# A change to a kernel

A Trainium2 kernel in raw Bass. Each change is traced through the code before it is run; then its result is given, and at the end why.

## The inputs

From the reference program:

~~~python
kernel_name = 'mk_sandwich_d1_jaxref_r4_55cc02'
~~~

The reference program's inputs, by name, type and shape:

~~~text
L0_attn_query: float32 [2, 2048, 256]
L0_attn_key_param: float32 [1, 32, 256]
L0_attn_Wq: float32 [256, 256]
L0_attn_bq: float32 [256]
L0_attn_Wk: float32 [256, 256]
L0_attn_bk: float32 [256]
L0_attn_Wv: float32 [256, 256]
L0_attn_bv: float32 [256]
L0_attn_Wo: float32 [256, 256]
L0_attn_bo: float32 [256]
L0_ffn_slot_query: float32 [1, 16, 256]
L0_ffn_d_Wq: float32 [256, 256]
L0_ffn_d_Wk: float32 [256, 256]
L0_ffn_d_Wv: float32 [256, 256]
L0_ffn_d_Wo: float32 [256, 256]
L0_ffn_d_bq: float32 [256]
L0_ffn_d_bk: float32 [256]
L0_ffn_d_bv: float32 [256]
L0_ffn_d_bo: float32 [256]
L0_ffn_c_Wq: float32 [256, 256]
L0_ffn_c_Wk: float32 [256, 256]
L0_ffn_c_Wv: float32 [256, 256]
L0_ffn_c_Wo: float32 [256, 256]
L0_ffn_c_bq: float32 [256]
L0_ffn_c_bk: float32 [256]
L0_ffn_c_bv: float32 [256]
L0_ffn_c_bo: float32 [256]
L0_ffn_e_ln_g: float32 [16, 256]
L0_ffn_e_ln_b: float32 [16, 256]
L0_ffn_e_W1: float32 [16, 256, 1024]
L0_ffn_e_b1: float32 [16, 1024]
L0_ffn_e_Wg: float32 [16, 256, 1024]
L0_ffn_e_bg: float32 [16, 1024]
L0_ffn_e_W2: float32 [16, 1024, 256]
L0_ffn_e_b2: float32 [16, 256]
~~~

## The kernel

This version passes the check below. Parts that the changes do not touch are left out, as marked.

~~~python
from contextlib import ExitStack
import concourse.bass as bass
from concourse import mybir
ALU = mybir.AluOpType
ACT = mybir.ActivationFunctionType
F32 = mybir.dt.float32
BF16 = mybir.dt.bfloat16
I32 = mybir.dt.int32
AX_X = mybir.AxisListType.X
P = 128
D = 256
C = D // P
NB, L = 2, 2048
NH, DH = 16, 16
NS = 32
NE, FF = 16, 1024
# ... lines 17 to 19 left out
NG = NB * L // GT
GB = L // GT
KT = L // P
HR = TG * NH
# ... lines 24 to 28 left out
def build(nc, A, out):
    with ExitStack() as ctx:
# ... lines 31 to 41 left out
        yn = work[:, 4096:8192].rearrange("p (t d) -> p t d", d=D)
# ... lines 43 to 50 left out
        sq = sb("sq", [NE, D])
# ... lines 52 to 65 left out
        ident = sb("ident", [P, P])
        mask = sb("mask", [P, 8])
        masks = sb("masks", [P, 8])
        sel = sb("sel", [P, NE])
# ... lines 70 to 77 left out
        bcol = miscT[:, 128:146].rearrange("p (v m) -> p v m", m=2)
        ABQ, ABK, ABV, DBQ, DBK, DBV, CBQ, CBK, CBV = range(9)
# ... lines 80 to 103 left out
        tauf = sb("tauf", [P, HR])
# ... lines 105 to 116 left out
        nmax = sb("nmax", [P, 2])
        ssum = sb("ssum", [P, 2])
        rsum = sb("rsum", [P, 2])
# ... lines 120 to 126 stand in the diff
        hid = yT[0:NE, 1, 256:512]
        lng = xin[0:NE, 0, :]
        lnb = xin[0:NE, 1, :]
# ... lines 130 to 133 left out
        hT = sb("hT", [P, 2, NE])
# ... lines 135 to 138 left out
        slotT = sb("slotT", [P, C, NB, NE])
        hidT = sb("hidT", [P, C, NB, NE])
# ... lines 141 to 177 left out
        pe_part = sem("pe_part")
        dve_part = sem("dve_part")
# ... lines 180 to 197 left out
        tau_ready = sem("tau_ready")
        lowered = sem("lowered")
# ... lines 200 to 211 left out
        s_sb = sem("s_sb")
# ... lines 213 to 215 left out
        pT_sb = sem("pT_sb")
        g_ps = sem("g_ps")
        slots = sem("slots")
# ... lines 219 to 252 left out
        bT = bank[0:2]; bZ = bank[2:4]; bA = bank[4:6]
        psH = bank[6][:, 0:D]
        psO = bank[7][:, 0:D]
# ... lines 256 to 265 stand in the diff
        def biases(names):
            return [(brow[2 * v:2 * v + 2, :], A[name].rearrange("(m p) -> m p", p=P), w_in) for v, name in names]
        def weight(w, name, form, s):
# ... lines 269 to 273 left out
        first_by_scalar = [(sq[:, :], A['L0_ffn_slot_query'][0], w_in), (b2, A['L0_ffn_e_b2'], w_in)] + biases(rows_of[6:]) + [
            (bo3[:, a, :], A[name].rearrange("(o d) -> o d", o=1).broadcast_to([3, D]), bo_in)
# ... lines 276 to 282 left out
        def _(sp):
            def load(i, b):
                sp.dma_start(xin[:, :, :], xs[:, b, bass.ds(i * TG - b * KT, TG), :]).then_inc(xin_in, 16)
            load(0, 0)
            for dst, src, s in first_by_sync:
                sp.dma_start(dst, src).then_inc(s, 16)
            def next_load(i, b):
                sp.wait_ge(y_ready, i * TG)
# ... lines 291 to 293 left out
            sp.dma_start(x[:, :, :], xt).then_inc(x_in, 16)
# ... lines 295 to 297 left out
            sp.wait_ge(settled, NB)
            for dst, src in ((lng, A['L0_ffn_e_ln_g']), (lnb, A['L0_ffn_e_ln_b']),
# ... lines 300 to 304 left out
                sp.dma_start(dst, src).then_inc(w_in2, 16)
            def expert(e, q, k):
                dst = ring[q][:, k, :]
                if k == 2:
                    dst = dst.rearrange("p (j d) -> p j d", j=J)
                if k < 2:
                    src = A[('L0_ffn_e_W1', 'L0_ffn_e_Wg')[k]].rearrange("e (p c) f -> p e (c f)", c=C)[:, e, :]
                else:
                    src = A['L0_ffn_e_W2'].rearrange("e (j p) d -> p e j d", j=J)[:, e, :, :]
                sp.dma_start(dst, src).then_inc(e_in[q][k], 16)
            sp.wait_ge(a_ps, KT)
            for k in range(2):
                expert(0, 0, k)
            sp.wait_ge(a_ps, 2 * KT)
            for w, name, form in ((cWq, 'L0_ffn_c_Wq', "(p c) n -> p c n"), (cWk, 'L0_ffn_c_Wk', "(p c) n -> p c n"),
                                  (cWv, 'L0_ffn_c_Wv', "(p c) n -> p c n"), (cWo, 'L0_ffn_c_Wo', "(c p) n -> p c n")):
                sp.dma_start(w, A[name].rearrange(form, c=C)).then_inc(w_in3, 16)
            for k in range(3):
# ... lines 323 to 330 stand in the diff
                    if k < 2:
                        sp.wait_ge(up_ps, it * 6 + (2 * (q - 3) + k + 1))
                    else:
                        sp.wait_ge(down_ps, it * 3 + (q - 2))
                    expert(it * 3 + q, q, k)
            with sp.Fori(1, NE // EB) as it:
# ... lines 337 to 340 left out
            def store(j, q):
                sp.wait_ge(c_out, j + 1)
                sp.dma_start(ot[:, bass.ds(j * TG, TG), :], co[:, q, :, :]).then_inc(stored[q], 16)
# ... lines 344 to 346 left out
            sp.wait_ge(stored[0], 16 * NG // 2)
            sp.wait_ge(stored[1], 16 * NG // 2)
        @block.gpsimd
        def _(pool):
            pool.memset(ident[:, :], 0.0).then_inc(consts, 1)
            pool.memset(mask[:, :], 1.0).then_inc(consts, 1)
# ... lines 353 to 364 left out
            pool.affine_select(out=mask[:, :], in_=mask[:, :], compare_op=ALU.is_ge, fill=0.0, base=0,
                               pattern=[[-DH, 8]], channel_multiplier=1).then_inc(consts, 1)
            pool.wait_ge(consts, n + 2)
            pool.affine_select(out=mask[:, :], in_=mask[:, :], compare_op=ALU.is_ge, fill=0.0, base=DH - 1,
                               pattern=[[DH, 8]], channel_multiplier=-1).then_inc(consts, 1)
            pool.wait_ge(consts, n + 3)
            pool.tensor_scalar(masks[:, :], mask[:, :], SCALE, None, ALU.mult).then_inc(consts, 1)
# ... lines 372 to 379 left out
            def roots(k, i):
                if k == 2 and not (isinstance(i, int) and i == 0):
                    hold(yn_ready, i * TG)
                hold(mean[k], i * TG + TG)
                pool.tensor_scalar(veps[:, k, :], mv[:, k, :, 1], EPS, None, ALU.add).then_inc(vare[k], 1)
                pool.tensor_scalar(shift[:, k, :], mv[:, k, :, 0], -1.0, None, ALU.mult).then_inc(vare[k], 1)
                pool.wait_ge(vare[k], i * 2 + 2)
                pool.tensor_tensor(rstd[:, k, :], veps[:, k, :], mhalf[:, :], ALU.pow).then_inc(root[k], 1)
                pool.wait_ge(root[k], i + 1)
                pool.tensor_tensor(shift[:, k, :], shift[:, k, :], rstd[:, k, :], ALU.mult).then_inc(rst[k], 1)
            def values(g):
                b = g // GB
                for t in range(TG):
                    if g > 0:
                        pool.wait_ge(h_ps, g * TG + (t + 1 - TG))
                    pool.tensor_tensor(bdh[:, t, :, :].rearrange("p a (j e) -> p (a j) e", e=DH),
                                       vrep[:, g * TG + t - b * NH, :].unsqueeze(1).broadcast_to([P, 16, DH]),
                                       jmask[:, :, :].rearrange("p a j -> p (a j)").unsqueeze(2).broadcast_to([P, 16, DH]),
                                       ALU.mult).then_inc(bd_ready, 1)
            def lower(i, b):
                pool.wait_ge(tau_ready, i + 1)
                z3 = scr[b][:, :, bass.ds(i * TG - b * KT, TG), :]
                pool.tensor_tensor(z3, z3, tauf[:, :].rearrange("p (h t) -> p h t", h=NH).unsqueeze(3)
                                   .broadcast_to([P, NH, TG, NS]), ALU.subtract).then_inc(lowered, 1)
            def slot_root(b):
                pool.wait_ge(smean, 2 * b + 2)
                pool.tensor_scalar(sveps[:, :], smv[:, 1:2], EPS, None, ALU.add).then_inc(srst, 1)
                pool.wait_ge(srst, 2 * b + 1)
# ... lines 408 to 416 stand in the diff
                values(g)
                if g > 0:
                    roots(1, g - 1)
                if i + 2 < NG:
# ... lines 421 to 427 stand in the diff
                roots(1, g - 1)
                roots(2, g - 1)
            slot_root(0)
            slot_root(1)
            def lay_by(it, q, first=False):
                if not first:
                    pool.wait_ge(up_ps, it * 6 + 2 * (q - 2))
                pool.tensor_copy(hcol[:, q, :, 0:NB], hidT[:, :, :, bass.ds(it * 3 + q, 1)].rearrange("p c b o -> p c (b o)"))\
                    .then_inc(hcol_ready, 1)
            pool.wait_ge(dve_part, PREP + 2 * MS)
# ... lines 438 to 451 left out
            def out_roots(j):
                hold(c_mean, j * TG + TG)
                pool.tensor_scalar(veps[:, 0, :], mv[:, 0, :, 1], EPS, None, ALU.add).then_inc(c_vare, 1)
                pool.tensor_scalar(shift[:, 0, :], mv[:, 0, :, 0], -1.0, None, ALU.mult).then_inc(c_vare, 1)
# ... lines 456 to 458 left out
                pool.tensor_tensor(shift[:, 0, :], shift[:, 0, :], rstd[:, 0, :], ALU.mult).then_inc(c_rst, 1)
# ... lines 460 to 477 left out
        def _(act):
# ... lines 479 to 494 left out
            def put_scores(i, b, tiles):
                for t in tiles:
                    act.wait_ge(z_ps, i * TG + (t + 1))
                    act.activation(scr[b][:, :, bass.ds(i * TG + (t - b * KT), 1), :].rearrange("p h o s -> p (h o) s"),
                                   bZ[t % 2][:, :].rearrange("p (h s) -> p h s", h=NH), ACT.Copy).then_inc(z_sb, 1)
# ... lines 500 to 502 left out
            def signs(i, b):
                act.wait_ge(lowered, i + 1)
                act.activation(above[:, :].rearrange("p (h t s) -> p h t s", h=NH, t=TG),
                               scr[b][:, :, bass.ds(i * TG - b * KT, TG), :], ACT.Sign, bias=tiny[:, 0:1],
                               accum_out=ahead[:, bass.ds(i, 1)]).then_inc(signed, 1)
            def put_heads(g, steps=range(TG + 2)):
                for t in steps:
                    n = g * TG + t
                    if t < TG:
                        act.wait_ge(a_ps, n + 1)
                        if n >= 2:
                            act.wait_ge(h_ps, n - 1)
                        act.activation(aT[:, t % 2, :], bA[t % 2][:, :], ACT.Relu).then_inc(a_sb, 1)
                    if 1 <= t < TG + 1:
                        act.wait_ge(h_ps, n)
                        if n >= 3:
                            act.wait_ge(o_ps, n - 2)
                        act.activation(hoT[:, n % 2, :, :].rearrange("p m n -> p (m n)"), psH, ACT.Copy).then_inc(h_sb, 1)
                    if t >= 2:
                        act.wait_ge(o_ps, n - 1)
                        if t == 2 and g >= 2:
                            act.wait_ge(x_new, g - 1)
                        act.activation(o[:, g % 2, t - 2, :], psO, ACT.Copy).then_inc(o_sb, 1)
            def norm_o(g):
                act.wait_ge(rst[1], g + 1)
                for t in range(TG):
                    scaled(1, t, o[:, g % 2, t, :], o[:, g % 2, t, :]).then_inc(o_norm, 1)
            def second_norm(g):
                act.wait_ge(rst[2], g + 1)
                if g == GB:
                    act.wait_ge(g_ps, KT // 2)
                for t in range(TG):
                    scaled(2, t, yn[:, (g % GB) * TG + t, :], x[:, g * TG + t, :]).then_inc(yn_ready, 1)
            def put_norm(g):
                b, at = g // GB, (g % GB) * GT
                act.wait_ge(ynT_ps, g + 1)
                for c in range(C):
                    act.activation(ynT[:, b, c, at:at + GT], bT[c][:, :], ACT.Copy).then_inc(ynT_sb, 1)
                for m in range(2):
                    act.wait_ge(s_ps, g * 2 + (m + 1))
                    act.activation(s_all[:, m, at:at + GT], bA[m][:, :], ACT.Identity,
                                   bias=dconst[:, m:m + 1]).then_inc(s_sb, 1)
            def exponentials(b):
                for m in range(2):
                    act.wait_ge(maxed, NMX * (b + 1))
                    act.activation(s_all[:, m, :], s_all[:, m, :], ACT.Exp, bias=nmax[:, m:m + 1],
                                   accum_out=ssum[:, m:m + 1]).then_inc(exped, 1)
            def put_probabilities(b):
                for k in range(KT // 2):
                    n = b * (KT // 2) + k
                    act.wait_ge(pT_ps, n + 1)
                    if n >= 2:
                        act.wait_ge(g_ps, n - 1)
                    act.activation(pT[:, k % 2, :], bA[k % 2][:, :], ACT.Copy).then_inc(pT_sb, 1)
# ... lines 557 to 571 left out
            for i in range(GB - 2, NG):
# ... lines 573 to 576 left out
                if g >= 0:
                    put_heads(g, range(1, 2))
                if g > 0:
                    norm_o(g - 1)
                if g >= 0:
                    put_heads(g, range(2, 3))
# ... lines 583 to 585 left out
                    norm_y(i + 2)
                if g > 0:
                    second_norm(g - 1)
                if g >= 0:
# ... lines 590 to 613 stand in the diff
                act.wait_ge(pred, e + 1)
                act.activation(gate, pre, ACT.Silu).then_inc(silued, 1)
            def exps(j, q):
                act.wait_ge(c_sub, j * 2 + 2)
# ... lines 618 to 651 left out
        def _(pe):
# ... lines 653 to 660 left out
            def scores_of(i, tiles):
                pe.wait_ge(yT_sb, i * 2 + 2)
                for t in tiles:
# ... lines 664 to 666 left out
                    pe.matmul(bZ[t % 2][:, :], ones3[:, :], zb3[:, :], start=True, stop=False)
                    for c in range(C):
                        mm = pe.matmul(bZ[t % 2][:, :], yT[:, c, t * P:(t + 1) * P], Wz[:, c, :],
                                       start=False, stop=(c == C - 1))
                    mm.then_inc(z_ps, 1)
            def heads_of(g, steps=range(TG + 2)):
# ... lines 673 to 679 stand in the diff
                    if t < TG:
                        if n >= 2:
                            pe.wait_ge(a_sb, n - 1)
                        for k in range(4):
                            mm = pe.transpose(bA[t % 2][:, k * P:(k + 1) * P], w[:, n - b * NH, k * P:(k + 1) * P], ident[:, :])
                        mm.then_inc(a_ps, 1)
                    if 1 <= t < TG + 1:
                        pe.wait_ge(a_sb, n)
                        pe.wait_ge(bd_ready, n)
                        if n >= 2:
                            pe.wait_ge(h_sb, n - 1)
                        for m in range(2):
                            for half in range(2):
                                mm = pe.matmul(psH[:, m * P:(m + 1) * P], bdh[:, t - 1, half, :],
                                               aT[:, (t - 1) % 2, (2 * m + half) * P:(2 * m + half + 1) * P],
                                               start=(half == 0), stop=(half == 1))
                        mm.then_inc(h_ps, 1)
                    if t >= 2:
                        pe.wait_ge(h_sb, n - 1)
                        if n >= 3:
                            pe.wait_ge(o_sb, n - 2)
                        pe.matmul(psO, ones3[:, :], ab3[:, 0:D], start=True, stop=False)
                        for m in range(2):
                            mm = pe.matmul(psO, hoT[:, (n - 1) % 2, m, :], aWo[:, m, :], start=False, stop=(m == 1))
                        mm.then_inc(o_ps, 1)
            def norm_of(g):
                b, gb = g // GB, g % GB
                pe.wait_ge(yn_ready, (g + 1) * TG)
                if g == 0:
                    pe.wait_ge(yT_sb, 2 * NG)
                else:
                    pe.wait_ge(ynT_sb, 2 * g)
                for t in range(TG):
                    for c in range(C):
                        mm = pe.transpose(bT[c][:, t * P:(t + 1) * P], yn[:, gb * TG + t, c::C], ident[:, :])
                mm.then_inc(ynT_ps, 1)
                pe.wait_ge(ynT_sb, 2 * (g + 1))
                for m in range(2):
                    if g > 0:
                        pe.wait_ge(s_sb, 2 * g)
                    for c in range(C):
                        mm = pe.matmul(bA[m][:, :], Wd[:, c, m * P:(m + 1) * P], ynT[:, b, c, gb * GT:(gb + 1) * GT],
                                       start=(c == 0), stop=(c == C - 1))
                    mm.then_inc(s_ps, 1)
            def sums(b):
                pe.wait_ge(s_sb, 2 * GB * (b + 1))
                pe.wait_ge(exped, 2 * b + 2)
                for k in range(KT // 2 + 1):
                    if k < KT // 2:
                        n = b * (KT // 2) + k
                        if n >= 2:
                            pe.wait_ge(pT_sb, n - 1)
                        for u in range(2):
                            for m in range(2):
                                mm = pe.transpose(bA[k % 2][:, (u * 2 + m) * P:(u * 2 + m + 1) * P],
                                                  s_all[:, m, (2 * k + u) * P:(2 * k + u + 1) * P], ident[:, :])
                        mm.then_inc(pT_ps, 1)
                    if k >= 1:
# ... lines 738 to 768 stand in the diff
            for c in range(C):
                pe.transpose(bank[7][:, c * NS:(c + 1) * NS], kp[:, c::C], ident[0:NS, 0:NS])
                pe.transpose(bank[7][:, 64 + c * NE:64 + (c + 1) * NE], sq[:, c::C], ident[0:NE, 0:NE])
                pe.transpose(bank[7][:, 96 + c * NE:96 + (c + 1) * NE], b2[:, c::C], ident[0:NE, 0:NE])
            pe.transpose(bank[7][:, 128:146], brow, ident[0:18, 0:18]).then_inc(pe_part, 1)
            def turn_weight(w, bk):
                for m in range(2):
                    for c in range(C):
                        mm = pe.transpose(bank[bk][:, (m * 2 + c) * P:(m * 2 + c + 1) * P], w[:, c, m * P:(m + 1) * P],
                                          ident[:, :])
                mm.then_inc(pe_part, 1)
            turn_weight(aWq, 5)
            pe.wait_ge(dve_part, M_MISC)
# ... lines 782 to 785 left out
            mm.then_inc(pe_part, 1)
            turn_y(0)
            pe.wait_ge(dve_part, M_KQ)
# ... lines 789 to 792 left out
            mm.then_inc(pe_part, 1)
            for m in range(2):
                mm = pe.matmul(bank[6][0:3, m * 256:(m + 1) * 256], bq3[:, 0, m, :], bdK[:, m, :, :], start=True, stop=True)
            mm.then_inc(pe_part, 1)
            pe.wait_ge(dve_part, M_ZB)
# ... lines 798 to 804 left out
            mm.then_inc(pe_part, 1)
            for m in range(2):
                pe.matmul(bank[6][:, 0:D], aKT4[:, m, :], aWv[:, m, :], start=(m == 0), stop=False)
            pe.matmul(bank[6][:, 0:D], ones1, bvrow, start=False, stop=True).then_inc(pe_part, 1)
            turn_y(1)
            scores_of(0, range(2, TG))
            pe.wait_ge(dve_part, M_DQ)
# ... lines 812 to 817 left out
            mm.then_inc(pe_part, 1)
            scores_of(1, range(2))
            for i in range(NG):
                g = i - GB
                if g == 0:
                    pe.wait_ge(dve_part, PREP)
                if g >= 0:
                    heads_of(g, range(3))
                if i + 1 < NG:
                    scores_of(i + 1, range(2, TG))
                if g >= 0:
                    heads_of(g, range(3, TG + 2))
                if i + 2 < NG:
                    turn_y(i + 2)
                if g > 0:
                    norm_of(g - 1)
                if i + 2 < NG:
                    scores_of(i + 2, range(2))
            heads_of(4)
            norm_of(3)
# ... lines 838 to 857 stand in the diff
                for c in range(C):
                    mm = pe.transpose(bank[6][:, (m * 2 + c) * P:(m * 2 + c + 1) * P], cWq[:, c, m * P:(m + 1) * P], ident[:, :])
            for g, rows_ in ((0, b1), (1, bg)):
                mm = pe.transpose(bank[7][:, g * P:(g + 1) * P], rows_, ident[:, :])
            mm.then_inc(pe_part, 1)
            pe.wait_ge(dve_part, PREP + 2 * MS)
# ... lines 864 to 896 left out
            def expert(h, k, first=False, last=False, recent=True):
                e, q, n = h * 3 + k, k % 3, (k + 1) % 3
                if not last:
                    grow(e + 1, h + (k + 1) // 3, n, 0, recent)
                turn_up(e, q)
                if not first:
                    turn_down(e - 1, first=recent is False and k == 1)
                if not last:
                    grow(e + 1, h + (k + 1) // 3, n, 1, recent)
                shrink(e, h + k // 3, q)
# ... lines 907 to 923 left out
            mm.then_inc(pe_part, 1)
            pe.wait_ge(dve_part, CS + 1)
# ... lines 926 to 935 left out
            mm.then_inc(pe_part, 1)
            pe.wait_ge(dve_part, CS + 2)
# ... lines 938 to 979 left out
        def _(v):
# ... lines 981 to 1021 left out
            v.wait_ge(pe_part, M_MISC)
            v.tensor_copy(miscT[:, :], bank[7][:, 0:146]).then_inc(dve_part, 1)
            v.wait_ge(pe_part, M_AQ)
            v.tensor_copy(aWqT.rearrange("p m c q -> p (m c q)"), bank[5][:, :]).then_inc(dve_part, 1)
            v.wait_ge(dve_part, M_AQ)
            v.wait_ge(pe_part, M_KQ)
            for m in range(2):
                own(v.tensor_scalar(aKT[:, m, :], bank[4][:, m * NS:(m + 1) * NS], bcol[:, ABK, m:m + 1], None, ALU.add), wait=m == 1)
            for a, k in ((0, ABQ), (1, CBQ)):
                for m in range(2):
                    own(v.tensor_copy(bq3[:, a, m, :], bcol[:, k, m:m + 1].broadcast_to([P, 3])), wait=False)
            own(spread(bdK[:, 0, :, :], aKT[:, 0, :], masks), wait=False)
            spread(bdK[:, 1, :, :], aKT[:, 1, :], masks).then_inc(dve_part, 1)
            for m in range(2):
                own(v.tensor_copy(aKT4[:, m, :].rearrange("p (j s) -> p j s", j=4),
                                  aKT[:, m, :].unsqueeze(1).broadcast_to([P, 4, NS])), wait=False)
            v.wait_ge(pe_part, M_WZ)
            own(v.tensor_copy(Wz[:, 0, :], bZ[0][:, :]), wait=False)
            v.tensor_copy(Wz[:, 1, :], bZ[1][:, :]).then_inc(dve_part, 1)
            v.wait_ge(pe_part, M_ZB)
            split3(zb3[:, :], bank[6][0:3, :]).then_inc(dve_part, 1)
            def fold_dispatch():
                v.wait_ge(pe_part, M_DK)
                v.tensor_copy(dWkT.rearrange("p m c q -> p (m c q)"), bank[5][:, :]).then_inc(dve_part, 1)
                v.wait_ge(pe_part, M_DQ)
                for m in range(2):
                    own(v.tensor_scalar(dQT[:, m, :], bank[4][:, 64 + m * NE:64 + (m + 1) * NE], bcol[:, DBQ, m:m + 1], None,
                                        ALU.add), wait=m == 1)
                own(spread(bdQ[:, 0, :, :], dQT[:, 0, :], masks), wait=False)
                spread(bdQ[:, 1, :, :], dQT[:, 1, :], masks).then_inc(dve_part, 1)
                v.wait_ge(pe_part, M_V)
                v.tensor_copy(vrep[:, :, :].rearrange("p h e -> p (h e)"), bank[6][:, 0:D]).then_inc(dve_part, 1)
            def keep_dispatch():
                v.wait_ge(pe_part, M_WD)
                own(v.tensor_copy(Wd[:, :, :].rearrange("p c n -> p (c n)"), bank[4][:, :]), wait=False)
                v.tensor_copy(dconst[:, :], bank[7][:, 0:2]).then_inc(dve_part, 1)
            rows = [P, NH, TG, NS]
# ... lines 1059 to 1068 left out
            def threshold(i):
                v.wait_ge(topped, i * TG + TG)
                for k in range(1, TOP):
                    v.tensor_tensor(top[:, :, k], top[:, :, k], top[:, :, k - 1], ALU.add).then_inc(cum, 1)
                    v.wait_ge(cum, i * 9 + k)
                v.scalar_tensor_tensor(out=top[:, :, :], in0=top[:, :, :], scalar=-1.0,
                                       in1=rk[:, :].unsqueeze(1).broadcast_to([P, HR, TOP]),
                                       op0=ALU.add, op1=ALU.mult).then_inc(cum, 1)
                v.wait_ge(cum, i * 9 + 8)
                v.tensor_reduce(tau[:, :], top[:, :, :], AX_X, ALU.max).then_inc(cum, 1)
            def scores_at(i, b):
                return scr[b][:, :, bass.ds(i * TG - b * KT, TG), :]
            def subtract(i, b):
                v.wait_ge(cum, i * 9 + 9)
                v.tensor_tensor(d3, scores_at(i, b), tau3, ALU.subtract).then_inc(diff, 1)
            def count(i):
                v.wait_ge(relued, i + 1)
                if not (isinstance(i, int) and i == 0):
                    v.wait_ge(signed, i)
                v.tensor_scalar(above[:, :], d[:, :], 0.0, None, ALU.is_gt).then_inc(newton, 1)
# ... lines 1089 to 1095 stand in the diff
                v.tensor_reduce(tot[:, 0, bass.ds(i - b * GB, 1)], cnt[:, :], AX_X, ALU.add).then_inc(newton, 1)
                v.reciprocal(rcnt[:, :], cnt[:, :]).then_inc(newton, 1)
                v.wait_ge(newton, i * NW + 6)
                v.scalar_tensor_tensor(out=rcnt[:, :], in0=exc[:, :], scalar=-1.0, in1=rcnt[:, :],
                                       op0=ALU.add, op1=ALU.mult).then_inc(newton, 1)
                if not (isinstance(i, int) and i == 0):
# ... lines 1102 to 1107 stand in the diff
                v.tensor_scalar(tot[:, 1, :], ahead[:, b * GB:(b + 1) * GB], float(HR * NS), 0.5, ALU.add, ALU.mult)\
                    .then_inc(checked, 1)
                v.wait_ge(checked, b * 5 + 1)
# ... lines 1111 to 1119 left out
                with v.If(parts[0] + parts[1] + parts[2] + parts[3] > 0):
                    with v.Fori(0, GB) as g:
                        z3 = scr[b][:, :, bass.ds(g * TG, TG), :]
                        with v.Fori(0, FIXES) as s:
# ... lines 1124 to 1127 left out
                            v.tensor_reduce(cnt[:, :], a3, AX_X, ALU.add).then_inc(fix, 1)
                            v.tensor_reduce(exc[:, :], d3, AX_X, ALU.add).then_inc(fix, 1)
# ... lines 1130 to 1134 left out
                            v.scalar_tensor_tensor(out=rcnt[:, :], in0=exc[:, :], scalar=-1.0, in1=rcnt[:, :],
                                                   op0=ALU.add, op1=ALU.mult).then_inc(fix, 1)
                            v.wait_ge(fix, at + 7)
                            v.tensor_tensor(z3, z3, rcnt3, ALU.subtract).then_inc(fix, 1)
# ... lines 1139 to 1142 left out
            def output_statistics(g):
                for t in range(TG):
                    v.wait_ge(o_sb, g * TG + (t + 1))
                    v.bn_stats(stats[:, 1, t, :], o[:, g % 2, t, :]).then_inc(stat[1], 1)
                v.wait_ge(stat[1], g * TG + TG)
                for t in range(TG):
                    v.bn_aggr(mv[:, 1, t, :], stats[:, 1, t, :]).then_inc(mean[1], 1)
            def join(g):
                v.wait_ge(o_norm, g * TG + TG)
                tiles = x[:, g * TG:(g + 1) * TG, :]
                v.tensor_tensor(tiles, tiles, o[:, g % 2, :, :], ALU.add).then_inc(x_new, 1)
# ... lines 1154 to 1157 left out
            def group_maximum(g):
                v.wait_ge(s_sb, 2 * g + 2)
                at = (g % GB) * GT
                for m in range(2):
                    v.tensor_reduce(pmax[:, m, g % GB:g % GB + 1], s_all[:, m, at:at + GT], AX_X, ALU.max).then_inc(maxed, 1)
            def batch_maximum(b):
# ... lines 1164 to 1166 left out
                v.tensor_scalar(nmax[:, :], smax[:, :], -1.0, None, ALU.mult).then_inc(maxed, 1)
            def to_slots(b, step):
                p0, s0 = PREP + b * ND, b * NSL
                if step == 0:
                    v.wait_ge(exped, 2 * b + 2)
# ... lines 1172 to 1197 stand in the diff
                    v.bn_aggr(smv[:, :], sstats[:, :]).then_inc(smean, 1)
                    v.wait_ge(smean, 2 * b + 2)
                    v.wait_ge(srst, 2 * b + 2)
                    v.tensor_scalar(hid, slot, smv[:, 0:1], srstd[:, 0:1], ALU.subtract, ALU.mult).then_inc(slots, 1)
                    v.wait_ge(slots, s0 + 6)
                    v.tensor_tensor(hid, hid, lng, ALU.mult).then_inc(slots, 1)
                    v.wait_ge(slots, s0 + 7)
# ... lines 1205 to 1212 stand in the diff
            first_statistics(1)
            v.wait_ge(bo_in, 32)
            own(split3(ab3[:, :], bo3.rearrange("p a d -> p (a d)")))
            sort_top(0, range(2))
            fold_dispatch()
# ... lines 1218 to 1234 stand in the diff
                g = i - GB
                subtract(i, 1)
                if g > 0:
                    output_statistics(g - 1)
# ... lines 1239 to 1241 left out
                    sort_top(i + 1, range(2))
                if g > 0:
                    join(g - 1)
# ... lines 1245 to 1258 stand in the diff
            group_maximum(3)
            batch_maximum(0)
            v.wait_ge(w_in2, 16 * N_W2)
            own(v.tensor_tensor(sq[:, :], sq[:, :], dbo, ALU.add))
# ... lines 1263 to 1283 stand in the diff
            v.tensor_copy(bT1.rearrange("p e g j -> p g e j"), bank[7][:, 0:2 * P].rearrange("p (g e j) -> p g e j", g=2, j=J))\
                .then_inc(hbias, 1)
            v.wait_ge(hbias, 1)
            for b in range(NB):
                own(v.tensor_tensor(slotT[:, :, b, :], slotT[:, :, b, :], b2T, ALU.add), wait=b == NB - 1)
            def keep_down(e):
                v.wait_ge(down_ps, e + 1)
                v.tensor_copy(dn, bank[6][0:NB, 0:D]).then_inc(dn_sb, 1)
            def add_down(e):
                v.wait_ge(dnT_ps, e + 1)
                v.tensor_tensor(newT[:, :, :, bass.ds(e, 1)].rearrange("p c b o -> p c (b o)"),
                                bank[7][:, 0:C * NB].rearrange("p (c b) -> p c b", c=C),
                                slotT[:, :, :, bass.ds(e, 1)].rearrange("p c b o -> p c (b o)"), ALU.add).then_inc(down_sb, 1)
            def expert(h, k, first=False):
                e, q = h * 3 + k, k % 3
                v.wait_ge(up_ps, e * 2 + 2)
                v.tensor_copy(ugT[q], bank[q][:, :]).then_inc(ug_sb, 1)
                if not first:
                    keep_down(e - 1)
                v.wait_ge(ugT_ps, e + 1)
                v.tensor_tensor(pre.rearrange("p g (a j) b -> p (g a) j b", a=2),
                                bank[3 + q][:, :].rearrange("p (j k x) -> p k j x", j=4, k=4)[:, :, :, 0:NB],
                                bT1[:, bass.ds(e, 1), :, :].rearrange("p o g (a j) -> p (o g a) j", a=2).unsqueeze(3)
                                .broadcast_to([P, 4, 4, NB]), ALU.add).then_inc(pred, 1)
                v.wait_ge(silued, e + 1)
                v.tensor_tensor(ug[:, q, :, :], gate[:, 0, :, :], gate[:, 1, :, :], ALU.mult).then_inc(ug_ready, 1)
                if not first:
                    add_down(e - 1)
# ... lines 1312 to 1317 left out
            v.wait_ge(pe_part, CP + 2)
            for m in range(2):
                own(v.tensor_scalar(cKT[:, m, :, :], bank[0][:, m * 32:(m + 1) * 32].rearrange("p (b e) -> p b e", b=NB),
                                    bcol[:, CBK, m:m + 1], None, ALU.add), wait=False)
                own(v.tensor_scalar(cVT[:, m, :, :], bank[0][:, 64 + m * 32:64 + (m + 1) * 32].rearrange("p (b e) -> p b e", b=NB),
                                    bcol[:, CBV, m:m + 1], None, ALU.add))
            for m in range(2):
                for b in range(NB):
                    own(spread(cbK[:, m, b, :, :], cKT[:, m, b, :], masks), wait=False)
                    last = spread(cbV[:, m, b, :, :], cVT[:, m, b, :], mask)
                    if m == 0 or b == 0:
                        own(last, wait=False)
            last.then_inc(dve_part, 1)
            v.wait_ge(pe_part, CP + 3)
# ... lines 1332 to 1334 left out
            split3(cb3[:, :], bank[5][0:3, :]).then_inc(dve_part, 1)
            def soften(j, q):
                for u in range(2):
# ... lines 1338 to 1342 left out
                    v.tensor_tensor(prob[:, q, 2 * u:2 * u + 2, :].rearrange("p t (h e) -> p (t h) e", e=NE), ps,
                                    cm.unsqueeze(2).broadcast_to([P, 32, NE]), ALU.subtract).then_inc(c_sub, 1)
# ... lines 1345 to 1400 left out
~~~

## The check

Each version is built for the chip and then run in the instruction-level simulator with its race detector on. The run must end, and the outputs must be finite and agree with the reference within bounds. A version can fail by a data race, a semaphore race, a deadlock, NaN or inf, wrong values, a read of memory that it has not written, or a refusal by the build. The simulator fills memory that was never written with NaN and refuses most reads of bytes that still belong to an earlier tile. The race detector takes semaphore waits and drains, with what follows from them, as order. Queue order serves between TensorE's matmuls and transposes, except in the row-tile case below; on another engine it does not order a compute instruction's write after an earlier compute instruction's read, whatever the distance. It also counts as data races, when nothing orders them, two engines on one PSUM bank and 32-partition quadrant, reads included; two matmuls from different row tiles of one tiling mode into one bank and quadrant; and two Pool instructions in which different Q7 cores both read or both write the same 16 partitions, the cores being counted from each operand's start partition. A wait on an engine's compute instruction covers its earlier compute instructions. Most reads of SBUF or PSUM bytes last written under another tensor's name are refused, padding included.

## Change 1, to the kernel above

~~~diff
--- before.py
+++ after.py
@@ -120,7 +120,6 @@
         pT = aT
         dWv = d[:, 0:512].rearrange("p (c n) -> p c n", c=C)
         dWo = d[:, 512:1024].rearrange("p (c n) -> p c n", c=C)
-        gn = y[:, 0:2, :]
         zm = y[:, 2, :].rearrange("p (m n) -> p m n", m=2)
         gT = yT[:, 0, :].rearrange("p (c m n) -> p c m n", c=C, m=2)
         slot = yT[0:NE, 1, 0:256]
@@ -256,10 +255,10 @@
         N_W2, N_W3 = 7, 4
         (M_MISC, M_AQ, M_KQ, M_WZ, M_ZB, M_DK, M_DQ, M_V, M_WD) = range(1, 10)
         PREP = M_WD
-        (D_GT, D_Z, D_H, D_SLOT, D_T) = range(1, 6)
+        (D_Z, D_H, D_SLOT, D_T) = range(1, 5)
         ND = D_T
-        (S_G, S_GT, S_ZM, S_H, S_SLOT, S_T) = range(1, 7)
-        MS = 6
+        (S_GT, S_ZM, S_H, S_SLOT, S_T) = range(1, 6)
+        MS = S_T
         NMX = 2 * GB + 2
         CP = PREP + 2 * ND
         CS = PREP + 2 * MS
@@ -323,8 +322,10 @@
                 expert(1, 1, k)
             sp.wait_ge(x_new, NG)
             expert(0, 0, 2)
+            sp.wait_ge(g_ps, KT // 2 + KT // 4)
+            expert(2, 2, 2)
             sp.wait_ge(g_ps, 2 * (KT // 2))
-            for k in range(3):
+            for k in range(2):
                 expert(2, 2, k)
             def refill(it, q):
                 for k in range(3):
@@ -408,9 +409,10 @@
                 pool.tensor_tensor(srstd[:, :], sveps[:, :], mhalf[0:NE, 0:1], ALU.pow).then_inc(srst, 1)
             roots(0, 0)
             roots(0, 1)
-            with pool.Fori(0, GB) as i:
+            with pool.Fori(0, GB - 1) as i:
                 roots(0, i + 2)
                 lower(i, 0)
+            roots(0, GB + 1)
             pool.wait_ge(dve_part, PREP)
             for i in range(GB, NG):
                 g = i - GB
@@ -421,7 +423,8 @@
                     roots(0, i + 2)
                 if g > 0:
                     roots(2, g - 1)
-                lower(i, 1)
+                if i < NG - 1:
+                    lower(i, 1)
             for g in range(GB, NG + 1):
                 if g < NG:
                     values(g)
@@ -590,24 +593,35 @@
                     put_heads(g, range(3, TG + 2))
                 if i + 2 < NG:
                     put_yT(i + 2)
+                if i == NG - 1:
+                    signs(i, 1)
                 if g > 0:
                     put_norm(g - 1)
                 if i + 2 < NG:
                     put_scores(i + 2, (i + 2) // GB, range(2))
-                signs(i, i // GB)
-            for g in range(GB, NG):
-                norm_o(g - 1)
-                if g == GB + 1:
-                    put_heads(g)
-                    exponentials(0)
-                    put_probabilities(0)
-                second_norm(g - 1)
-                if g != GB + 1:
-                    put_heads(g)
-                put_norm(g - 1)
-            norm_o(NG - 1)
-            second_norm(NG - 1)
-            put_norm(NG - 1)
+                if i < NG - 1:
+                    signs(i, i // GB)
+            norm_o(3)
+            second_norm(3)
+            put_heads(4)
+            put_norm(3)
+            norm_o(4)
+            put_heads(5)
+            exponentials(0)
+            norm_o(5)
+            put_probabilities(0)
+            second_norm(4)
+            put_heads(6)
+            put_norm(4)
+            second_norm(5)
+            put_norm(5)
+            norm_o(6)
+            put_heads(7)
+            second_norm(6)
+            put_norm(6)
+            norm_o(7)
+            second_norm(7)
+            put_norm(7)
             exponentials(1)
             put_probabilities(1)
             with act.Fori(0, NE) as e:
@@ -673,7 +687,9 @@
                 b = g // GB
                 pe.wait_ge(settled, b + 1)
                 if g >= 2:
-                    pe.wait_ge(s_sb, 2 * (g - 1))
+                    pe.wait_ge(s_sb, {6: 8, 7: 12}.get(g, 2 * (g - 1)))
+                if g == 6:
+                    pe.wait_ge(pT_sb, KT // 2)
                 w = scr[b].rearrange("p h j s -> p h (j s)")
                 for t in steps:
                     n = g * TG + t
@@ -738,31 +754,28 @@
                         pe.wait_ge(pT_sb, b * (KT // 2) + k)
                         for u in range(2):
                             kt = 2 * (k - 1) + u
-                            for m in range(2):
-                                mm = pe.matmul(bZ[m][:, 0:D], pT[:, (k - 1) % 2, (u * 2 + m) * P:(u * 2 + m + 1) * P],
-                                               yn[:, kt, :], start=(kt == 0), stop=(kt == KT - 1))
+                            for c in range(C):
+                                mm = pe.matmul(bZ[c][:, 0:2 * P], yn[:, kt, c::C],
+                                               pT[:, (k - 1) % 2, u * 2 * P:(u + 1) * 2 * P],
+                                               start=(kt == 0), stop=(kt == KT - 1))
                         mm.then_inc(g_ps, 1)
             def to_slots(b, step):
-                pe.wait_ge(dve_part, PREP + b * MS + (S_G, S_GT, S_ZM, S_H, S_SLOT)[step])
+                pe.wait_ge(dve_part, PREP + b * MS + (S_GT, S_ZM, S_H, S_SLOT)[step])
                 if step == 0:
-                    for c in range(C):
-                        for m in range(2):
-                            mm = pe.transpose(bZ[0][:, (c * 2 + m) * P:(c * 2 + m + 1) * P], gn[:, m, c::C], ident[:, :])
+                    for m in range(2):
+                        for c in range(C):
+                            mm = pe.matmul(bZ[0][:, m * P:(m + 1) * P], gT[:, c, m, :], dWv[:, c, m * P:(m + 1) * P],
+                                           start=(c == 0), stop=(c == C - 1))
                 elif step == 1:
                     for m in range(2):
-                        for c in range(C):
-                            mm = pe.matmul(bZ[1][:, m * P:(m + 1) * P], gT[:, c, m, :], dWv[:, c, m * P:(m + 1) * P],
-                                           start=(c == 0), stop=(c == C - 1))
+                        mm = pe.matmul(bZ[1][:, m * NE:(m + 1) * NE], zm[:, m, :], sel[:, :], start=True, stop=True)
                 elif step == 2:
                     for m in range(2):
-                        mm = pe.matmul(bZ[0][:, m * NE:(m + 1) * NE], zm[:, m, :], sel[:, :], start=True, stop=True)
-                elif step == 3:
-                    for m in range(2):
-                        mm = pe.matmul(bZ[1][0:NE, 0:D], hT[:, m, :], dWo[:, m, :], start=(m == 0), stop=(m == 1))
+                        mm = pe.matmul(bZ[0][0:NE, 0:D], hT[:, m, :], dWo[:, m, :], start=(m == 0), stop=(m == 1))
                 else:
                     for c in range(C):
-                        pe.transpose(bZ[0][:, c * NE:(c + 1) * NE], slot[:, c::C], ident[0:NE, 0:NE])
-                        mm = pe.transpose(bZ[0][:, 32 + c * NE:32 + (c + 1) * NE], hid[:, c::C], ident[0:NE, 0:NE])
+                        pe.transpose(bZ[1][:, c * NE:(c + 1) * NE], slot[:, c::C], ident[0:NE, 0:NE])
+                        mm = pe.transpose(bZ[1][:, 32 + c * NE:32 + (c + 1) * NE], hid[:, c::C], ident[0:NE, 0:NE])
                 mm.then_inc(pe_part, 1)
             pe.wait_ge(consts, 14 + TOP)
             pe.wait_ge(w_in, 16 * N_W0)
@@ -838,20 +851,19 @@
             heads_of(5)
             pe.wait_ge(w_in2, 16 * N_W2)
             sums(0)
+            heads_of(6)
             norm_of(4)
             to_slots(0, 0)
-            heads_of(6)
+            norm_of(5)
             to_slots(0, 1)
-            norm_of(5)
+            heads_of(7)
             to_slots(0, 2)
-            heads_of(7)
+            norm_of(6)
+            norm_of(7)
             to_slots(0, 3)
-            norm_of(6)
-            to_slots(0, 4)
-            norm_of(7)
             pe.wait_ge(dve_part, PREP + MS)
             sums(1)
-            for step in range(5):
+            for step in range(4):
                 to_slots(1, step)
             pe.wait_ge(w_in3, 16 * N_W3)
             for m in range(2):
@@ -1089,7 +1101,7 @@
                 v.tensor_reduce(exc[:, :], d3, AX_X, ALU.add).then_inc(newton, 1)
                 v.wait_ge(newton, i * NW + 1)
                 v.tensor_reduce(cnt[:, :], a3, AX_X, ALU.add).then_inc(newton, 1)
-            def settle(i, b):
+            def settle(i, b, last=False):
                 v.wait_ge(newton, i * NW + 3)
                 v.tensor_scalar(cnt[:, :], cnt[:, :], 1.0, None, ALU.max).then_inc(newton, 1)
                 v.wait_ge(newton, i * NW + 4)
@@ -1102,6 +1114,10 @@
                     v.wait_ge(lowered, i)
                 v.wait_ge(newton, i * NW + 7)
                 v.tensor_tensor(tauf[:, :], tau[:, :], rcnt[:, :], ALU.add).then_inc(tau_ready, 1)
+                if last:
+                    v.wait_ge(tau_ready, i + 1)
+                    v.tensor_tensor(scores_at(i, b), scores_at(i, b), tauf[:, :].rearrange("p (h t) -> p h t", h=NH)
+                                    .unsqueeze(3).broadcast_to(rows), ALU.subtract).then_inc(lowered, 1)
             def check(b):
                 v.wait_ge(signed, GB * (b + 1))
                 v.wait_ge(newton, GB * (b + 1) * NW)
@@ -1172,26 +1188,25 @@
                     v.reciprocal(rsum[:, :], ssum[:, :]).then_inc(slots, 1)
                     v.wait_ge(slots, s0 + 1)
                     v.wait_ge(g_ps, (b + 1) * (KT // 2))
-                    v.tensor_scalar(gn[:, 0, :], bZ[0][:, 0:D], rsum[:, 0:1], None, ALU.mult).then_inc(slots, 1)
-                    v.tensor_scalar(gn[:, 1, :], bZ[1][:, 0:D], rsum[:, 1:2], None, ALU.mult).then_inc(dve_part, 1)
+                    v.tensor_copy(gT[:, 0, :, :], bZ[0][:, 0:2 * P].rearrange("p (m n) -> p m n", m=2)).then_inc(slots, 1)
+                    v.tensor_copy(gT[:, 1, :, :], bZ[1][:, 0:2 * P].rearrange("p (m n) -> p m n", m=2)).then_inc(dve_part, 1)
                 elif step == 1:
-                    v.wait_ge(pe_part, p0 + D_GT)
-                    v.tensor_copy(gT.rearrange("p c m n -> p (c m n)"), bZ[0][:, :]).then_inc(dve_part, 1)
-                elif step == 2:
                     v.wait_ge(pe_part, p0 + D_Z)
                     for m in range(2):
-                        z_ = v.tensor_tensor(zm[:, m, :].rearrange("p (h j) -> p h j", h=8),
-                                             bZ[1][:, m * P:(m + 1) * P].rearrange("p (h j) -> p h j", h=8),
-                                             mask[:, :].unsqueeze(2).broadcast_to([P, 8, DH]), ALU.mult)
+                        z_ = v.scalar_tensor_tensor(out=zm[:, m, :].rearrange("p (h j) -> p h j", h=8),
+                                                    in0=bZ[0][:, m * P:(m + 1) * P].rearrange("p (h j) -> p h j", h=8),
+                                                    scalar=rsum[:, m:m + 1],
+                                                    in1=mask[:, :].unsqueeze(2).broadcast_to([P, 8, DH]),
+                                                    op0=ALU.mult, op1=ALU.mult)
                         z_.then_inc((slots, dve_part)[m], 1)
-                elif step == 3:
+                elif step == 2:
                     v.wait_ge(pe_part, p0 + D_H)
                     for m in range(2):
-                        h_ = v.tensor_scalar(hT[:, m, :], bZ[0][:, m * NE:(m + 1) * NE], bcol[:, DBV, m:m + 1], None, ALU.add)
+                        h_ = v.tensor_scalar(hT[:, m, :], bZ[1][:, m * NE:(m + 1) * NE], bcol[:, DBV, m:m + 1], None, ALU.add)
                         h_.then_inc((slots, dve_part)[m], 1)
-                elif step == 4:
+                elif step == 3:
                     v.wait_ge(pe_part, p0 + D_SLOT)
-                    v.tensor_tensor(slot, bZ[1][0:NE, 0:D], sq[:, :], ALU.add).then_inc(slots, 1)
+                    v.tensor_tensor(slot, bZ[0][0:NE, 0:D], sq[:, :], ALU.add).then_inc(slots, 1)
                     v.wait_ge(slots, s0 + 5)
                     v.bn_stats(sstats[:, :], slot).then_inc(smean, 1)
                     v.wait_ge(smean, 2 * b + 1)
@@ -1205,8 +1220,8 @@
                     v.tensor_tensor(hid, hid, lnb, ALU.add).then_inc(dve_part, 1)
                 else:
                     v.wait_ge(pe_part, p0 + D_T)
-                    v.tensor_copy(slotT[:, :, b, :], bZ[0][:, 0:32].rearrange("p (c e) -> p c e", c=C)).then_inc(slots, 1)
-                    v.tensor_copy(hidT[:, :, b, :], bZ[0][:, 32:64].rearrange("p (c e) -> p c e", c=C)).then_inc(dve_part, 1)
+                    v.tensor_copy(slotT[:, :, b, :], bZ[1][:, 0:32].rearrange("p (c e) -> p c e", c=C)).then_inc(slots, 1)
+                    v.tensor_copy(hidT[:, :, b, :], bZ[1][:, 32:64].rearrange("p (c e) -> p c e", c=C)).then_inc(dve_part, 1)
                     v.wait_ge(slots, s0 + NSL)
             NW = 7
             NSL = 8
@@ -1218,17 +1233,18 @@
             sort_top(0, range(2, TG))
             threshold(0)
             keep_dispatch()
-            def batch_of_scores(i, b):
+            def batch_of_scores(i, b, last=False):
                 subtract(i, b)
                 first_statistics(i + 2)
                 sort_top(i + 1, range(2))
                 count(i)
                 sort_top(i + 1, range(2, TG))
-                settle(i, b)
+                settle(i, b, last)
                 threshold(i + 1)
             batch_of_scores(0, 0)
-            with v.Fori(1, GB) as i:
+            with v.Fori(1, GB - 1) as i:
                 batch_of_scores(i, 0)
+            batch_of_scores(GB - 1, 0, last=True)
             check(0)
             v.wait_ge(x_in, 16)
             for i in range(GB, NG):
@@ -1245,14 +1261,14 @@
                 count(i)
                 if i + 1 < NG:
                     sort_top(i + 1, range(2, TG))
-                settle(i, 1)
+                settle(i, 1, last=i == NG - 1)
                 if i + 1 < NG:
                     threshold(i + 1)
                 if g > 1:
                     group_maximum(g - 2)
             output_statistics(3)
+            check(1)
             join(3)
-            check(1)
             group_maximum(2)
             output_statistics(4)
             join(4)
@@ -1263,21 +1279,20 @@
             output_statistics(5)
             join(5)
             to_slots(0, 0)
+            output_statistics(6)
             group_maximum(4)
             to_slots(0, 1)
-            output_statistics(6)
             join(6)
+            group_maximum(5)
             to_slots(0, 2)
-            group_maximum(5)
-            to_slots(0, 3)
             output_statistics(7)
             join(7)
-            to_slots(0, 4)
+            to_slots(0, 3)
             group_maximum(6)
-            to_slots(0, 5)
             group_maximum(7)
             batch_maximum(1)
-            for step in range(6):
+            to_slots(0, 4)
+            for step in range(5):
                 to_slots(1, step)
             v.wait_ge(pe_part, CP + 1)
             own(v.tensor_copy(cWqT.rearrange("p m c q -> p (m c q)"), bank[6][:, :]), wait=False)
~~~

### Trace

1. Hunks in order.
- `gn` view dropped. D_ and S_ stages are renumbered: ND 5 to 4, MS 6 to 5.
- sp: `expert(2, 2, 2)` now issues at g_ps 8+4=12. k 0 and 1 stay at 16.
- pool: `lower` is skipped for i=3 and i=7, and `roots(0, GB + 1)` is unrolled.
- act: signs(7) moves before put_norm(2), and the tail order is written out.
- PE: heads_of(6) and (7) get new s_sb values and a pT_sb wait. `sums` now writes the transposed product. Slot steps drop from 5 to 4 with bZ banks swapped, and the tail order changes.
- DVE: `settle(last)` lowers tiles 3 and 7. The slot steps are rewritten, check(1) precedes join(3), and the tail order changes.

2. Sizes: KT=16 and GB=4. Waits such as `2 * GB * (b + 1)` and the explicit heads 4..7 fit NG=8, TG=4.

3. Can `lowered`, now incremented by two engines, be met by the wrong increment? settle(3) runs `v.wait_ge(lowered, i)` with 3 before tauf is written, so the DVE increment is the fourth. Pool's fifth needs tau_ready 5, and settle(4) waits for lowered 4 before giving it. The same holds at i=7 (7, then 8). The order is total.

4. DVE lowering hazards. The RAW on tauf is closed by `v.wait_ge(tau_ready, i + 1)`, and only DVE increments tau_ready. DVE's subtract read the same scores earlier, and queue order does not cover WAR. Where is its completion taken? settle waits for newton i*7+7, and the newton chain begins in count after `relued`. The Relu's own wait is left out, but it reads the d that subtract produces, and `diff` exists for that. The later tauf write in settle(4) waits for lowered 4, which is DVE's own completed read. check(b) waits for signed, whose Sign waited for lowered 4 or 8, so z3 is complete. Shapes [P,16,4,32] match Pool's old form, with offset 12 in both batches.

5. Did the dropped Pool `lower` carry order for mv or rstd slot 0? first_statistics(i+2) needs xin refilled, and `next_load` waits for y_ready. y_ready follows norm_y(i+1), hence roots(0,i+1). That chain does not use lowered. Pool roots cover 0, 1, 2..4, 5, then 6 and 7: none lost.

6. signs(7) and check(1). Act reaches signs(7) after put_heads(3). DVE reaches lowered 8 needing relued 8, o_norm 12 and s_sb 4 (put_norm(1), done in act's i=6). After that, output_statistics(3) needs o_sb 16, issued by act before signs(7). check(1) gets signed 8, and put_norm(2) follows. No cycle. settled 2 no longer implies put_norm(2), but heads_of(4) waits for s_sb 6 itself. The printed destinations of the w_in2 loads are xin and d, which put_norm does not touch; the others are left out.

7. Tail, run by hand.
- Act norm_o(3) takes os3, second_norm(3) takes join(3), then heads(4) and put_norm(3).
- norm_o(4) needs roots(1,4), after values(5) with h_ps 20. Then heads(5) with x_new 4.
- DVE gives group_maximum(3), batch_maximum(0) and os5. exponentials(0) runs. norm_o(5) needs roots(2,4) (join(4), yn_ready 16), values(6) (h_ps 24) and os5: all available.
- PE sums(0) pairs with put_probabilities(0). DVE join(5), then step 0 on g_ps 8.
- PE heads(6) has bd_ready 28, and act heads(6) follows second_norm(4). DVE os6, then group_maximum(4) on s_sb 10 from norm_of(4).
- PE step 0 waits S_GT, given. norm_of(5) needs second_norm(5), so roots(2,5): join(5) and yn_ready 20, given. DVE step 1 takes D_Z, and PE step 1 takes S_ZM.
- norm_o(6) needs os6 and values(7) (h_ps 28). DVE join(6), group_maximum(5) and step 2 proceed. PE heads(7) needs s_sb 12.
- PE step 2 takes S_H. norm_of(6) needs join(6). DVE os7, then join(7) on norm_o(7), which follows put_norm(6). roots(2,7), slot_root(0), DVE step 3, PE norm_of(7) and step 3, and DVE step 4 all have their sources earlier. No cycle.

8. norm_o(5) now precedes second_norm(4) on act. Could join(5) rewrite mv slot 2 while Pool reads it for roots(2,4)? norm_o(5) waits for rst[1] 6. Pool increments that after roots(2,4), so the reads are covered. roots(2,5) holds for yn_ready 20 before overwriting rstd.

9. bA and aT sharing. heads_of(6) writes bA after sums(0). The last reader is put_probabilities(0), and `pe.wait_ge(pT_sb, KT // 2)` is 8, all of them. Its s_sb 8 covers put_norm(3). heads_of(7) waits for s_sb 12, after put_norm(5). norm_of(4) reaches bA only after ynT_sb 10, and put_norm(4) follows put_heads(6) on act; norm_of(6) is the same with 14. For aT, put_heads(6) follows second_norm(4), whose g_ps 8 shows every pT read finished.

10. s_all and yn. put_norm(4) overwrites batch 0 probabilities after that g_ps 8. second_norm(4) has the same wait before it writes yn. batch_maximum(1) rewrites nmax after DVE itself waited for exped 2.

11. Algebra. The new matmul gives out[d, (m n)] = sum of yn[tok, c::C] times pT[tok, m n]. pT columns `u*2P` to `(u+1)*2P` are m=0,1, so the copy into gT[:, c, m, :] matches the view. Rows were formerly scaled by rsum per n. In z, n is the partition, so `scalar=rsum[:, m:m + 1]` times mask gives the same result. Free size 256 fits a bank, and each bank has one open group. `scalar_tensor_tensor` takes one PSUM tensor and one SBUF tensor: legal. rsum is waited for at s0+1.

12. Banks in the steps. gT copies free both bZ (S_GT). Step 0 writes bZ[0], step 1 bZ[1] after S_ZM, step 2 bZ[0] after S_H, step 3 bZ[1] after S_SLOT. sums(1) waits for PREP+MS. The Trainium skill's PSUM page makes same-bank same-quadrant access by two engines an error; each handover here has a wait. The two sequential m groups clear only bits, and the first is complete by then.

13. Counts. slots: reciprocal 1, gT0 2, zm0 3, hT0 4, slot 5, hid 6 and 7, slotT 8, equal to NSL and to the s0+5, +6, +7 waits. dve_part: 5 per batch. pe_part: 4 per batch. The final slots wait also covers the rsum reads before batch 1 rewrites rsum, and g_ps 16 covers gT reads.

14. The early `expert(2, 2, 2)`. At g_ps 12, batch 1 has consumed kt 0..7, the first half of yn (work 4096:6144), which is 2048 columns, exactly one ring piece. Where ring[2][:, 2, :] lies is in left-out lines. The threshold fits that half, but nothing printed confirms it. Its semaphore e_in[2][2] is separate.

15. No fault is found in the printed lines. The riskiest visible access is heads_of(6) writing bA after sums(0), closed by the pT_sb wait of 8. The remaining risk is the hidden ring placement. The forecast is a pass.

Verdict before the run: it passes the check (chance of passing: 85 in 100).

### Result

The version passed the check.

## Why change 1 passed

A near version deadlocked:

~~~text
DeadlockException: Deadlock detected!
simulate(): machine quiescent with 21 timeline(s) still parked — deadlock:
  core 0 I-100: parked on SemWait { wait: SyncWait { sync_type: semaphore, id: 145, ant_name: Some("a_ps"), wait_mode: sem_ge_imm, wait_value: Some(32), wait_reg: None }, receive_overhead_ns: 0 }
  core 0 I-1220: parked on SemWait { wait: SyncWait { sync_type: semaphore, id: 145, ant_name: Some("a_ps"), wait_mode: sem_ge_imm, wait_value: Some(25), wait_reg: None }, receive_overhead_ns: 4 }
[cut]
~~~

From that version to this one:

~~~diff
--- before.py
+++ after.py
@@ -688,5 +688,7 @@
                 pe.wait_ge(settled, b + 1)
                 if g >= 2:
-                    pe.wait_ge(s_sb, 2 * (g - 1))
+                    pe.wait_ge(s_sb, {6: 8, 7: 12}.get(g, 2 * (g - 1)))
+                if g == 6:
+                    pe.wait_ge(pT_sb, KT // 2)
                 w = scr[b].rearrange("p h j s -> p h (j s)")
                 for t in steps:
~~~

The riskiest place is the move of `heads_of(6)` ahead of `norm_of(4)` on TensorE. Under the old formula `2 * (g - 1)`, g=6 asks for `s_sb` 10. The tenth increment belongs to `put_norm(4)`. That needs `ynT_ps` 5 from `norm_of(4)`, now behind the waiting `heads_of(6)`, and it also stands after `put_heads(6)` on ScalarE.

The near version differs only in these waits and shows the cycle. I-1220 is parked on `a_ps` 25, the value `act.wait_ge(a_ps, n + 1)` asks for at g=6, t=0. I-100, on `a_ps` 32, matches sp's `2 * KT` and follows from the same stall. The TensorE wait itself is not in the visible part of the message; the code gives it. Before change 1, `norm_of(4)` preceded `heads_of(6)`, so 10 could be reached.

`{6: 8, 7: 12}` lowers g=6 to 8, which is `put_norm(3)`, already fed by the earlier `norm_of(3)`. The entry for 7 equals the old formula; `norm_of(5)` precedes `heads_of(7)`.

Bank safety for `bA` survives: the last trip of `sums(0)` already waits for `pT_sb` 8, so by the code the added `pT_sb` wait repeats it. The deciding rule comes from the code: a queue cannot wait for an increment that depends on its own later instruction.

On a chip. No chip run of this version is shown, and a pass in the simulator leaves that open.

The trace in hindsight. The forecast was right. Step 9 decided it, with "Its s_sb 8 covers put_norm(3)"; step 7 found "No cycle" without testing this wait of `heads_of(6)`. Step 1 is false that `heads_of(7)` gets a new `s_sb` value: it was 12 and stays 12. Step 6 misplaces a wait: "DVE reaches lowered 8 needing relued 8, o_norm 12 and s_sb 4". At i=7 `settle` precedes `group_maximum(1)`, so VectorE's own wait for `s_sb` 4 comes afterwards; before `lowered` 8 its own `s_sb` wait is only for 2, in `group_maximum(0)`. `s_sb` 4 is reached by then all the same, since `o_norm` 12 follows `put_norm(1)` on ScalarE. Step 15 credits the new `pT_sb` wait, though `sums(0)` already makes it. Steps 4, 5, 6, 8 and 14 rested partly on left-out lines (the Relu's wait, `next_load`, the `w_in2` loads, `join`'s statistics, the ring placement). The pass settles them for the simulator only.

To carry over. When a block moves ahead of another on one engine's queue, recompute each wait in it whose value is a formula of the group index, and check that its last needed increment does not depend on a block now behind it.
